# A change to a kernel

A Trainium2 kernel in Tile for eight cores. Each change is traced through the code before it is run; then its result is given, and at the end why.

## The inputs

From the reference program:

~~~python
kernel_name = 'mk_xattn_ffn_d1_seqx_r2_36c7b2'
~~~

The reference program's inputs, by name, type and shape, before any split over the cores:

~~~text
x: bfloat16 [32, 100, 512]
ctx_1024: bfloat16 [32, 722, 512]
L0_xattn_WQ: bfloat16 [512, 512]
L0_xattn_WK: bfloat16 [512, 512]
L0_xattn_WV: bfloat16 [512, 512]
L0_xattn_Wfc: bfloat16 [512, 512]
L0_xattn_bfc: bfloat16 [512]
L0_ffn_gate_w: bfloat16 [16, 512]
L0_ffn_Wg: bfloat16 [16, 1024, 512]
L0_ffn_Wu: bfloat16 [16, 1024, 512]
L0_ffn_Wd: bfloat16 [16, 512, 1024]
L0_ffn_Ws_g: bfloat16 [1024, 512]
L0_ffn_Ws_u: bfloat16 [1024, 512]
L0_ffn_Ws_d: bfloat16 [512, 1024]
~~~

## The kernel

This version passes the check below.

~~~python
import concourse.bass as bass
import concourse.tile as tile
from concourse import mybir
from concourse.masks import make_identity
BF = mybir.dt.bfloat16
F32 = mybir.dt.float32
ALU = mybir.AluOpType
ACT = mybir.ActivationFunctionType
AX = mybir.AxisListType.X
P = 128
NB = 4
T = 100
D = 512
DC = D // P
H = 16
DK = 32
E = 16
EL = 2
F = 1024
FC = F // P
CAP = 12
NT = NB * T
R = 8
SL = NB * CAP
NEG = -1e30
GROUP = [list(range(8))]
SEGS = [(0, 0, 0, 12, 0), (1, 0, 12, 4, 0), (1, 1, 0, 8, 4), (2, 1, 8, 8, 0), (2, 2, 0, 4, 8), (3, 2, 4, 12, 0)]
BLOCKS = {0: [0], 1: [0, 1], 2: [1, 2], 3: [2]}
def input_shard_spec():
    ax = ("core_a", "core_b", "hbm")
    return {
        "x": (ax, None, None),
        "ctx_1024": (ax, None, None),
        "L0_ffn_Wg": (ax, None, None),
        "L0_ffn_Wu": (ax, None, None),
        "L0_ffn_Wd": (ax, None, None),
    }
def kernel(tc, ins, outs):
    nc = tc.nc
    out = outs[0]
    x, ctx = ins["x"], ins["ctx_1024"]
    from contextlib import ExitStack
    es = ExitStack()
    with es:
        cp = es.enter_context(tc.tile_pool(name="const", bufs=1))
        wp = es.enter_context(tc.tile_pool(name="wts", bufs=1))
        ap = es.enter_context(tc.tile_pool(name="acts", bufs=1))
        sp = es.enter_context(tc.tile_pool(name="small", bufs=4))
        tp = es.enter_context(tc.tile_pool(name="tmp", bufs=3))
        att = ExitStack()
        aw = att.enter_context(tc.tile_pool(name="att", bufs=1))
        at = att.enter_context(tc.tile_pool(name="attmp", bufs=2))
        pp = es.enter_context(tc.tile_pool(name="ps", bufs=3, space=bass.MemoryType.PSUM))
        def ps(tag, shape, dt=F32):
            return pp.tile(shape, dt, name="ps_" + tag, tag=tag, bufs={"s": 3, "t": 2, "m": 3}[tag])
        xt = aw.tile([T, NB, D], BF, name="xt")
        ct = aw.tile([T, NB, D], BF, name="ct")
        for b in range(NB):
            nc.scalar.dma_start(out=xt[:, b, :], in_=x[b, :, :])
        for b in range(0, NB, 2):
            nc.sync.dma_start(out=ct[:, b:b + 2, :], in_=ctx[b:b + 2, 0:T, :].rearrange("b t d -> t b d"))
        def wload(name, src, rows, cols, wp=wp):
            t = wp.tile([P, cols // P, rows], BF, name=name)
            nc.sync.dma_start_transpose(out=t[:], in_=src)
            return t
        wk = wload("wk", ins["L0_xattn_WK"][:, :], D, D, aw)
        wq = wload("wq", ins["L0_xattn_WQ"][:, :], D, D, aw)
        wv = wload("wv", ins["L0_xattn_WV"][:, :], D, D, aw)
        wfc = wload("wfc", ins["L0_xattn_Wfc"][:, :], D, D, aw)
        wsg = wload("wsg", ins["L0_ffn_Ws_g"][:, :], F, D)
        wsu = wload("wsu", ins["L0_ffn_Ws_u"][:, :], F, D)
        wsd = wload("wsd", ins["L0_ffn_Ws_d"][:, :], D, F)
        wg, wu, wd = [], [], []
        for e in range(EL):
            wg.append(wload("wg%d" % e, ins["L0_ffn_Wg"][e, :, :], F, D))
            wu.append(wload("wu%d" % e, ins["L0_ffn_Wu"][e, :, :], F, D))
        for e in range(EL):
            wd.append(wload("wd%d" % e, ins["L0_ffn_Wd"][e, :, :], D, F))
        ident = cp.tile([P, P], BF, name="ident")
        make_identity(nc, ident[:])
        nhalf = cp.tile([T, NB], F32, name="nhalf")
        nc.gpsimd.memset(nhalf[:], -0.5)
        kz = aw.tile([P, DC, 4, NT], BF, name="kz")
        for o in range(DC):
            (nc.vector if o < 2 else nc.gpsimd).memset(kz[:, o, :, :].bitcast(F32), 0.0)
        bfc = cp.tile([T, D], BF, name="bfc")
        nc.gpsimd.dma_start(out=bfc[:], in_=ins["L0_xattn_bfc"][:].unsqueeze(0).to_broadcast([T, D]))
        gw = cp.tile([E, D], BF, name="gw")
        nc.gpsimd.dma_start(out=gw[:], in_=ins["L0_ffn_gate_w"][:, :])
        def stats(src, mv):
            st = sp.tile([T, 6], F32, name="st")
            nc.vector.bn_stats(st[:], src)
            nc.vector.bn_aggr(mv, st[:])
        def rstd_of(var, n):
            r = sp.tile([T, n], F32, name="rstd%d" % n)
            nc.gpsimd.tensor_scalar(r[:], var, 1e-5, None, op0=ALU.add)
            nc.gpsimd.tensor_tensor(r[:], r[:], nhalf[:, :n], op=ALU.pow)
            return r
        xT = aw.tile([P, DC, NT], BF, name="xT")
        cT = aw.tile([P, DC, NT], BF, name="cT")
        for b in range(NB):
            pc = ps("t", [P, DC, T], BF)
            for c in range(DC):
                nc.tensor.transpose(pc[:, c, :], ct[:, b, c * P:(c + 1) * P], ident[:T, :T])
            nc.scalar.copy(cT[:, :, b * T:(b + 1) * T], pc[:])
        mv1 = cp.tile([T, NB, 2], F32, name="mv1")
        rs1 = []
        for g in range(2):
            for b in (2 * g, 2 * g + 1):
                stats(xt[:, b, :], mv1[:, b, :])
            rs1.append(rstd_of(mv1[:, 2 * g:2 * g + 2, 1], 2))
        for b in range(NB):
            xn = at.tile([T, D], BF, name="xn")
            nc.vector.tensor_scalar(xn[:], xt[:, b, :], mv1[:, b, 0:1], rs1[b // 2][:, b % 2:b % 2 + 1],
                                    op0=ALU.subtract, op1=ALU.mult)
            px = ps("t", [P, DC, T], BF)
            for c in range(DC):
                nc.tensor.transpose(px[:, c, :], xn[:, c * P:(c + 1) * P], ident[:T, :T])
            nc.scalar.copy(xT[:, :, b * T:(b + 1) * T], px[:])
        qT = aw.tile([P, DC, NT], BF, name="qT")
        for o in range(DC):
            pk = ps("m", [P, NT])
            for c in range(DC):
                nc.tensor.matmul(pk[:], wk[:, c, o * P:(o + 1) * P], cT[:, c, :], start=c == 0, stop=c == DC - 1)
            for i in range(4):
                s = slice(32 * i, 32 * i + 32)
                if i % 2:
                    nc.scalar.copy(kz[s, o, i, :], pk[s, :])
                else:
                    nc.vector.tensor_copy(kz[s, o, i, :], pk[s, :])
        for o in range(DC):
            pq = ps("m", [P, NT])
            for c in range(DC):
                nc.tensor.matmul(pq[:], wq[:, c, o * P:(o + 1) * P], xT[:, c, :], start=c == 0, stop=c == DC - 1)
            nc.scalar.mul(qT[:, o, :], pq[:], DK ** -0.5)
        mask = cp.tile([T, 4, T], BF, name="mask")
        nc.gpsimd.memset(mask[:], 0.0)
        nc.gpsimd.affine_select(out=mask[:], in_=mask[:], compare_op=ALU.is_ge, fill=NEG, base=0,
                                pattern=[[0, 4], [-1, T]], channel_multiplier=1)
        va = aw.tile([T, NB, H, DK + 1], BF, name="va")
        nc.gpsimd.memset(va[:, :, :, DK:DK + 1], 1.0)
        identf = cp.tile([P, P], F32, name="identf")
        make_identity(nc, identf[:])
        xb = aw.tile([T, NB, D], F32, name="xb")
        for b in range(NB):
            nc.gpsimd.tensor_tensor(xb[:, b, :], xt[:, b, :], bfc[:], op=ALU.add)
        gwT = cp.tile([P, DC, E], F32, name="gwT")
        def v_proj(b):
            pv = ps("m", [T, D])
            for c in range(DC):
                nc.tensor.matmul(pv[:], cT[:, c, b * T:(b + 1) * T], wv[:, c, :], start=c == 0, stop=c == DC - 1)
            nc.vector.tensor_copy(va[:, b, :, 0:DK], pv[:].rearrange("p (h k) -> p h k", k=DK))
        x1 = ap.tile([T, NB, D], F32, name="x1")
        hh = ap.tile([T, NB, D], BF, name="hh")
        hT = ap.tile([P, DC, NT], BF, name="hT")
        lg = ap.tile([T, NB, E], F32, name="lg")
        pex, pTs, yns, h32s = {}, {}, {}, {}
        def st_a(b, os):
            bs = slice(b * T, (b + 1) * T)
            if os[0] == 0:
                pex[b] = at.tile([T, H, T], BF, name="pex")
            for o in os:
                s_ps = ps("s", [T, 4, T])
                nc.tensor.matmul(s_ps[:], ident[:T, :T], mask[:], start=True, stop=False)
                nc.tensor.matmul(s_ps[:], qT[:, o, bs], kz[:, o, :, bs], start=False, stop=True)
                nm = sp.tile([T, 4], F32, name="nm")
                nc.vector.tensor_reduce(nm[:], s_ps[:], axis=AX, op=ALU.max, negate=True)
                for i in range(4):
                    nc.scalar.activation(pex[b][:, 4 * o + i, :], s_ps[:, i, :], ACT.Exp, bias=nm[:, i:i + 1])
        def st_b(b, g):
            if g == 0:
                pTs[b] = at.tile([T, H, T], BF, name="pT")
            pt = ps("t", [T, 8, T], BF)
            for h in range(8):
                nc.tensor.transpose(pt[:, h, :], pex[b][:, 8 * g + h, :], ident[:T, :T])
            nc.vector.tensor_copy(pTs[b][:, 8 * g:8 * g + 8, :], pt[:])
        def st_c(b, g):
            if g == 0:
                yns[b] = at.tile([T, H, DK], BF, name="yn")
            py = ps("m", [T, 8, DK + 1])
            for h in range(8):
                nc.tensor.matmul(py[:, h, :], pTs[b][:, 8 * g + h, :], va[:, b, 8 * g + h, :], start=True, stop=True)
            ri = sp.tile([T, 8], F32, name="ri")
            nc.vector.reciprocal(ri[:], py[:, :, DK])
            nc.vector.tensor_tensor(yns[b][:, 8 * g:8 * g + 8, :], py[:, :, 0:DK],
                                    ri[:].unsqueeze(2).to_broadcast([T, 8, DK]), op=ALU.mult)
        yTs = {}
        def st_d0(b):
            pyT = ps("t", [P, DC, T], BF)
            ynf = yns[b][:].rearrange("p h k -> p (h k)")
            for c in range(DC):
                nc.tensor.transpose(pyT[:, c, :], ynf[:, c * P:(c + 1) * P], ident[:T, :T])
            yTs[b] = at.tile([P, DC, T], BF, name="yT")
            nc.scalar.copy(yTs[b][:], pyT[:])
        def st_d1(b):
            pf = ps("m", [T, D])
            for c in range(DC):
                nc.tensor.matmul(pf[:], yTs[b][:, c, :], wfc[:, c, :], start=c == 0, stop=c == DC - 1)
            nc.vector.tensor_tensor(x1[:, b, :], pf[:], xb[:, b, :], op=ALU.add)
            mv = sp.tile([T, 2], F32, name="mv")
            stats(x1[:, b, :], mv[:])
            r = rstd_of(mv[:, 1:2], 1)
            nb = sp.tile([T, 1], F32, name="nb")
            nc.vector.scalar_tensor_tensor(nb[:], mv[:, 0:1], -1.0, r[:], op0=ALU.mult, op1=ALU.mult)
            h32s[b] = at.tile([T, D], F32, name="h32")
            nc.scalar.activation(h32s[b][:], x1[:, b, :], ACT.Identity, bias=nb[:], scale=r[:])
            nc.gpsimd.tensor_copy(hh[:, b, :], h32s[b][:])
        def st_e(b):
            bs = slice(b * T, (b + 1) * T)
            ph = ps("t", [P, DC, T])
            for c in range(DC):
                nc.tensor.transpose(ph[:, c, :], h32s[b][:, c * P:(c + 1) * P], identf[:T, :T])
            hf = at.tile([P, DC, T], F32, name="hf")
            nc.scalar.copy(hf[:], ph[:])
            nc.vector.tensor_copy(hT[:, :, bs], ph[:])
            pgl = ps("m", [T, E])
            for c in range(DC):
                nc.tensor.matmul(pgl[:], hf[:, c, :], gwT[:, c, :], start=c == 0, stop=c == DC - 1)
            nc.vector.tensor_copy(lg[:, b, :], pgl[:])
        st_a(0, [0, 1, 2])
        v_proj(0)
        st_a(0, [3])
        v_proj(1)
        st_a(1, [0, 1])
        pg = ps("t", [P, DC, E], BF)
        for c in range(DC):
            nc.tensor.transpose(pg[:, c, :], gw[:, c * P:(c + 1) * P], ident[:E, :E])
        nc.vector.tensor_copy(gwT[:], pg[:])
        v_proj(2)
        v_proj(3)
        st_b(0, 0)
        st_a(1, [2, 3])
        st_b(0, 1)
        st_c(0, 0)
        st_c(0, 1)
        for b in range(NB):
            n = b + 1
            m = b + 2
            if m < NB:
                st_a(m, [0, 1])
            st_d0(b)
            if n < NB:
                st_b(n, 0)
            if m < NB:
                st_a(m, [2, 3])
            st_d1(b)
            if n < NB:
                st_b(n, 1)
                st_c(n, 0)
                st_c(n, 1)
            if b > 0:
                st_e(b - 1)
        st_e(NB - 1)
        ones = cp.tile([NB * E, T], F32, name="ones")
        nc.gpsimd.memset(ones[:], 1.0)
        jv = cp.tile([T, CAP], F32, name="jv")
        nc.gpsimd.iota(jv[:], pattern=[[1, CAP]], base=1, channel_multiplier=0, allow_small_or_imprecise_dtypes=True)
        wmat = ap.tile([T, NB, 2, EL, R, 16], BF, name="wmat")
        nc.gpsimd.memset(wmat[:].rearrange("p b k e r i -> p (b k e r i)").bitcast(F32), 0.0)
        m = sp.tile([T, NB], F32, name="m")
        nc.vector.tensor_reduce(m[:], lg[:], axis=AX, op=ALU.max)
        nc.vector.tensor_tensor(lg[:], lg[:], m[:].unsqueeze(2).to_broadcast([T, NB, E]), op=ALU.subtract)
        ex = ap.tile([T, NB, E], F32, name="ex")
        nc.scalar.activation(ex[:], lg[:], ACT.Exp)
        sm = sp.tile([T, NB], F32, name="sm")
        nc.vector.tensor_reduce(sm[:], ex[:], axis=AX, op=ALU.add)
        rs = sp.tile([T, NB], F32, name="rs")
        nc.vector.reciprocal(rs[:], sm[:])
        sc = ap.tile([T, NB, E], F32, name="sc")
        nc.vector.tensor_tensor(sc[:], ex[:], rs[:].unsqueeze(2).to_broadcast([T, NB, E]), op=ALU.mult)
        NE = NB * E
        pst = ps("m", [NE, T])
        nc.tensor.transpose(pst[:], sc[:].rearrange("p b e -> p (b e)"), identf[:T, :T])
        scT = ap.tile([NE, T], F32, name="scT")
        nc.vector.tensor_copy(scT[:], pst[:])
        m8a = sp.tile([NE, 8], F32, name="m8a")
        nc.vector.max(m8a[:], scT[:])
        sc2 = ap.tile([NE, T], F32, name="sc2")
        nc.vector.match_replace(sc2[:], m8a[:], scT[:], -1.0)
        m8b = sp.tile([NE, 8], F32, name="m8b")
        nc.vector.max(m8b[:], sc2[:])
        maskT = ap.tile([NE, T], F32, name="maskT")
        nc.vector.tensor_scalar(maskT[:], scT[:], m8b[:, 3:4], None, op0=ALU.is_ge)
        posT = ap.tile([NE, T], F32, name="posT")
        nc.vector.tensor_tensor_scan(posT[:], ones[:], maskT[:], 0.0, op0=ALU.mult, op1=ALU.add)
        mposT = ap.tile([NE, T], BF, name="mposT")
        nc.vector.tensor_tensor(mposT[:], posT[:], maskT[:], op=ALU.mult)
        pmp = ps("m", [T, NE], BF)
        nc.tensor.transpose(pmp[:], mposT[:], ident[:NE, :NE])
        mpos = ap.tile([T, NB, E], F32, name="mpos")
        nc.vector.tensor_copy(mpos[:].rearrange("p b e -> p (b e)"), pmp[:])
        oh = ap.tile([T, NB, E, CAP], BF, name="oh")
        for b in range(NB):
            nc.vector.tensor_tensor(oh[:, b, :, :], mpos[:, b, :].unsqueeze(2).to_broadcast([T, E, CAP]),
                                    jv[:].unsqueeze(1).to_broadcast([T, E, CAP]), op=ALU.is_equal)
        snd = ap.tile([P, R, EL, DC, NB, CAP], BF, name="snd")
        rcv = ap.tile([P, R, EL, DC, SL], BF, name="rcv")
        for b in range(NB):
            for c2 in range(2):
                pd = ps("t", [P, 2, E * CAP])
                for c in range(2):
                    cc_ = 2 * c2 + c
                    nc.tensor.matmul(pd[:, c, :], hh[:, b, cc_ * P:(cc_ + 1) * P],
                                     oh[:, b, :, :].rearrange("p e j -> p (e j)"), start=True, stop=True)
                dst = snd[:, :, :, 2 * c2:2 * c2 + 2, b, :].rearrange("p s e c j -> p c (s e) j")
                src = pd[:].rearrange("p c (s j) -> p c s j", j=CAP)
                if c2:
                    nc.scalar.copy(dst, src)
                else:
                    nc.vector.tensor_copy(dst, src)
        att.close()
        fp = es.enter_context(tc.tile_pool(name="ffn", bufs=1))
        eos = [fp.tile([P, EL, D], BF, name="eos%d" % k) for k in range(3)]
        eor = [fp.tile([P, EL, D], BF, name="eor%d" % k) for k in range(3)]
        fin = [fp.tile([T, D], BF, name="fin%d" % b) for b in range(NB)]
        gat = [fp.tile([T, R, D], BF, name="gat%d" % b) for b in range(NB)]
        shared = [rcv[:].rearrange("p r e c s -> p r (e c s)")] + [t[:] for t in eor] + [t[:] for t in gat]
        with tc.collective(replica_groups=GROUP, shared_outs=shared, sems=8) as cc:
            sem = list(cc.sems)
            inc = cc.remote_dma_broadcast_einops(
                rcv[:].rearrange("p r e c s -> p r (e c s)"), snd[:].rearrange("p r e c b j -> p r (e c b j)"),
                remote_sem=sem[0], rearrange="R p S f -> S p R f")
            cc.wait_inc(sem[0], 16, acquire=[rcv[:]])
            wT = ap.tile([P, EL, 6, T], BF, name="wT")
            blk = {}
            n = 0
            for b in range(NB):
                for kk, k in enumerate(BLOCKS[b]):
                    blk[(b, k)] = n
                    n += 1
            for (b, k, i0, ni, j0) in SEGS:
                kk = BLOCKS[b].index(k)
                for e in range(EL):
                    nc.gpsimd.tensor_tensor(
                        wmat[:, b, kk, e, :, i0:i0 + ni],
                        oh[:, b, :, j0:j0 + ni].rearrange("p (r e) j -> p e r j", e=EL)[:, e, :, :],
                        sc[:, b, :].rearrange("p (r e) -> p e r", e=EL)[:, e, :].unsqueeze(2).to_broadcast([T, R, ni]),
                        op=ALU.mult)
            def ffn_up(wgt, wut, rhs_of, n, hdst, split):
                for f in range(FC):
                    fs = slice(f * P, (f + 1) * P)
                    g_ps, u_ps = ps("s", [P, n]), ps("m", [P, n])
                    for c in range(DC):
                        nc.tensor.matmul(g_ps[:], wgt[:, c, fs], rhs_of(c), start=c == 0, stop=c == DC - 1)
                    for c in range(DC):
                        nc.tensor.matmul(u_ps[:], wut[:, c, fs], rhs_of(c), start=c == 0, stop=c == DC - 1)
                    ga = tp.tile([P, NT], BF, name="ga")
                    nc.scalar.activation(ga[:, :n], g_ps[:], ACT.Gelu)
                    if split:
                        nc.vector.tensor_tensor(
                            hdst[:, f, :, :, :].rearrange("p k r i -> p r k i"),
                            ga[:, :n].rearrange("p (r k i) -> p r k i", r=R, k=3),
                            u_ps[:].rearrange("p (r k i) -> p r k i", r=R, k=3), op=ALU.mult)
                    else:
                        nc.vector.tensor_tensor(hdst[:, f, :], ga[:, :n], u_ps[:], op=ALU.mult)
            hs = fp.tile([P, FC, NT], BF, name="hs")
            ffn_up(wsg, wsu, lambda c: hT[:, c, :], NT, hs, False)
            for e in range(EL):
                pw = ps("t", [P, 6, T], BF)
                for (b, k), n in blk.items():
                    kk = BLOCKS[b].index(k)
                    nc.tensor.transpose(pw[:, n, :], wmat[:, b, kk, e, :, :].rearrange("p r i -> p (r i)"), ident[:T, :T])
                nc.vector.tensor_copy(wT[:, e, :, :], pw[:])
            def shared_down(b, po, stop):
                for f in range(FC):
                    nc.tensor.matmul(po[:], hs[:, f, b * T:(b + 1) * T], wsd[:, f, :], start=f == 0, stop=stop and f == FC - 1)
            for b in range(2):
                po = ps("t", [T, D])
                shared_down(b, po, True)
                nc.vector.tensor_tensor(x1[:, b, :], po[:], x1[:, b, :], op=ALU.add)
            he = [fp.tile([P, FC, 3, R, 16], BF, name="he%d" % e) for e in range(EL)]
            for e in range(EL):
                ffn_up(wg[e], wu[e], lambda c: rcv[:, :, e, c, :], R * SL, he[e], True)
            for k in range(3):
                for e in range(EL):
                    pe2 = ps("t", [P, D])
                    for f in range(FC):
                        nc.tensor.matmul(pe2[:], he[e][:, f, k, :, :].rearrange("p r i -> p (r i)"), wd[e][:, f, :],
                                         start=f == 0, stop=f == FC - 1)
                    if e:
                        nc.scalar.copy(eos[k][:, e, :], pe2[:])
                    else:
                        nc.vector.tensor_copy(eos[k][:, e, :], pe2[:])
                cc.remote_dma_broadcast_einops(
                    eor[k][:].rearrange("p e d -> p (e d)"), eos[k][:].rearrange("p e d -> p (e d)"),
                    remote_sem=sem[1 + k], rearrange="R (S p) f -> S (R p) f")
                cc.wait_inc(sem[1 + k], 16, acquire=[eor[k][:]])
            ov = out.rearrange("(r b) t d -> b t r d", b=NB)
            pos = {}
            for b in (2, 3):
                pos[b] = ps("s", [T, D])
                shared_down(b, pos[b], False)
            for b in range(NB):
                if b < 2:
                    pos[b] = ps("m", [T, D])
                last = (BLOCKS[b][-1], EL - 1)
                first = (BLOCKS[b][0], 0)
                for k in BLOCKS[b]:
                    for e in range(EL):
                        nc.tensor.matmul(pos[b][:], wT[:, e, blk[(b, k)], :], eor[k][:, e, :],
                                         start=b < 2 and (k, e) == first, stop=(k, e) == last)
                nc.vector.tensor_tensor(fin[b][:], pos[b][:], x1[:, b, :], op=ALU.add)
                cc.remote_dma_broadcast_einops(gat[b][:], fin[b][:], remote_sem=sem[4 + b], repeat="R p f -> S p R f")
                cc.wait_inc(sem[4 + b], 16, acquire=[gat[b][:]])
                nc.sync.dma_start(out=ov[b], in_=gat[b][:])
~~~

## The check

Each version is built for the chip and then run in the instruction-level simulator with its race detector on. The run must end, and the outputs must be finite and agree with the reference within bounds. A version can fail by a data race, a semaphore race, a deadlock, NaN or inf, wrong values, a read of memory that it has not written, or a refusal by the build. The simulator fills memory that was never written with NaN and refuses most reads of bytes that still belong to an earlier tile. Tile gives a tile its slot at its first write; tiles of one tag take their slots in the order in which the code first writes them, while other ready work may be reordered; a deadlock over slots is found when the kernel is built. The race detector takes semaphore waits and drains, with what follows from them, as order. Queue order serves between TensorE's matmuls and transposes, except in the row-tile case below; on another engine it does not order a compute instruction's write after an earlier compute instruction's read, whatever the distance. It also counts as data races, when nothing orders them, two engines on one PSUM bank and 32-partition quadrant, reads included; two matmuls from different row tiles of one tiling mode into one bank and quadrant; and two Pool instructions in which different Q7 cores both read or both write the same 16 partitions, the cores being counted from each operand's start partition. A wait on an engine's compute instruction covers its earlier compute instructions. Most reads of SBUF or PSUM bytes last written under another tensor's name are refused, padding included.

## Change 1, to the kernel above

~~~diff
--- before.py
+++ after.py
@@ -10,6 +10,7 @@
 P = 128
 NB = 4
 T = 100
+TC = 112
 D = 512
 DC = D // P
 H = 16
@@ -52,21 +53,28 @@
         at = att.enter_context(tc.tile_pool(name="attmp", bufs=2))
         pp = es.enter_context(tc.tile_pool(name="ps", bufs=3, space=bass.MemoryType.PSUM))
         def ps(tag, shape, dt=F32):
-            return pp.tile(shape, dt, name="ps_" + tag, tag=tag, bufs={"s": 3, "t": 2, "m": 3}[tag])
+            return pp.tile(shape, dt, name="ps_" + tag, tag=tag, bufs={"s": 2, "t": 2, "m": 2, "d": 2}[tag])
         xt = aw.tile([T, NB, D], BF, name="xt")
-        ct = aw.tile([T, NB, D], BF, name="ct")
-        for b in range(NB):
-            nc.scalar.dma_start(out=xt[:, b, :], in_=x[b, :, :])
+        cT = aw.tile([P, DC, NB, TC], BF, name="cT")
         for b in range(0, NB, 2):
-            nc.sync.dma_start(out=ct[:, b:b + 2, :], in_=ctx[b:b + 2, 0:T, :].rearrange("b t d -> t b d"))
+            nc.scalar.dma_start(out=xt[:, b:b + 2, :], in_=x[b:b + 2, :, :].rearrange("b t d -> t b d"))
         def wload(name, src, rows, cols, wp=wp):
             t = wp.tile([P, cols // P, rows], BF, name=name)
             nc.sync.dma_start_transpose(out=t[:], in_=src)
             return t
         wk = wload("wk", ins["L0_xattn_WK"][:, :], D, D, aw)
+        for b in range(NB):
+            nc.sync.dma_start_transpose(out=cT[:, :, b, :], in_=ctx[b, 0:TC, :])
         wq = wload("wq", ins["L0_xattn_WQ"][:, :], D, D, aw)
         wv = wload("wv", ins["L0_xattn_WV"][:, :], D, D, aw)
+        bfc = cp.tile([T, D], BF, name="bfc")
+        nc.scalar.dma_start(out=bfc[:], in_=ins["L0_xattn_bfc"][:].unsqueeze(0).to_broadcast([T, D]))
+        bf4 = cp.tile([DC, P], BF, name="bf4")
+        nc.scalar.dma_start(out=bf4[:], in_=ins["L0_xattn_bfc"][:].rearrange("(c p) -> c p", p=P))
         wfc = wload("wfc", ins["L0_xattn_Wfc"][:, :], D, D, aw)
+        xrT = aw.tile([P, DC, NT], BF, name="xrT")
+        nc.sync.dma_start_transpose(out=xrT[:], in_=x[:, :, :].rearrange("b t d -> (b t) d"))
+        gwb = wload("gwb", ins["L0_ffn_gate_w"][:, :], E, D)
         wsg = wload("wsg", ins["L0_ffn_Ws_g"][:, :], F, D)
         wsu = wload("wsu", ins["L0_ffn_Ws_u"][:, :], F, D)
         wsd = wload("wsd", ins["L0_ffn_Ws_d"][:, :], D, F)
@@ -78,37 +86,37 @@
             wd.append(wload("wd%d" % e, ins["L0_ffn_Wd"][e, :, :], D, F))
         ident = cp.tile([P, P], BF, name="ident")
         make_identity(nc, ident[:])
+        mask = cp.tile([T, 4, T], BF, name="mask")
+        nc.gpsimd.memset(mask[:], 0.0)
+        nc.gpsimd.affine_select(out=mask[:], in_=mask[:], compare_op=ALU.is_ge, fill=NEG, base=0,
+                                pattern=[[0, 4], [-1, T]], channel_multiplier=1)
         nhalf = cp.tile([T, NB], F32, name="nhalf")
-        nc.gpsimd.memset(nhalf[:], -0.5)
-        kz = aw.tile([P, DC, 4, NT], BF, name="kz")
-        for o in range(DC):
-            (nc.vector if o < 2 else nc.gpsimd).memset(kz[:, o, :, :].bitcast(F32), 0.0)
-        bfc = cp.tile([T, D], BF, name="bfc")
-        nc.gpsimd.dma_start(out=bfc[:], in_=ins["L0_xattn_bfc"][:].unsqueeze(0).to_broadcast([T, D]))
-        gw = cp.tile([E, D], BF, name="gw")
-        nc.gpsimd.dma_start(out=gw[:], in_=ins["L0_ffn_gate_w"][:, :])
+        nc.vector.memset(nhalf[:], -0.5)
+        onesP = cp.tile([P, T], F32, name="onesP")
+        nc.vector.memset(onesP[:], 1.0)
         def stats(src, mv):
             st = sp.tile([T, 6], F32, name="st")
             nc.vector.bn_stats(st[:], src)
             nc.vector.bn_aggr(mv, st[:])
         def rstd_of(var, n):
             r = sp.tile([T, n], F32, name="rstd%d" % n)
-            nc.gpsimd.tensor_scalar(r[:], var, 1e-5, None, op0=ALU.add)
+            nc.vector.tensor_scalar(r[:], var, 1e-5, None, op0=ALU.add)
             nc.gpsimd.tensor_tensor(r[:], r[:], nhalf[:, :n], op=ALU.pow)
             return r
+        kT = aw.tile([P, DC, NT], BF, name="kT")
+        qT = aw.tile([P, DC, NT], BF, name="qT")
         xT = aw.tile([P, DC, NT], BF, name="xT")
-        cT = aw.tile([P, DC, NT], BF, name="cT")
-        for b in range(NB):
-            pc = ps("t", [P, DC, T], BF)
-            for c in range(DC):
-                nc.tensor.transpose(pc[:, c, :], ct[:, b, c * P:(c + 1) * P], ident[:T, :T])
-            nc.scalar.copy(cT[:, :, b * T:(b + 1) * T], pc[:])
         mv1 = cp.tile([T, NB, 2], F32, name="mv1")
         rs1 = []
         for g in range(2):
             for b in (2 * g, 2 * g + 1):
                 stats(xt[:, b, :], mv1[:, b, :])
             rs1.append(rstd_of(mv1[:, 2 * g:2 * g + 2, 1], 2))
+        for o in range(DC):
+            pk = ps("m", [P, NB, T])
+            for c in range(DC):
+                nc.tensor.matmul(pk[:], wk[:, c, o * P:(o + 1) * P], cT[:, c, :, 0:T], start=c == 0, stop=c == DC - 1)
+            nc.scalar.copy(kT[:, o, :], pk[:].rearrange("p b t -> p (b t)"))
         for b in range(NB):
             xn = at.tile([T, D], BF, name="xn")
             nc.vector.tensor_scalar(xn[:], xt[:, b, :], mv1[:, b, 0:1], rs1[b // 2][:, b % 2:b % 2 + 1],
@@ -116,57 +124,45 @@
             px = ps("t", [P, DC, T], BF)
             for c in range(DC):
                 nc.tensor.transpose(px[:, c, :], xn[:, c * P:(c + 1) * P], ident[:T, :T])
-            nc.scalar.copy(xT[:, :, b * T:(b + 1) * T], px[:])
-        qT = aw.tile([P, DC, NT], BF, name="qT")
-        for o in range(DC):
-            pk = ps("m", [P, NT])
-            for c in range(DC):
-                nc.tensor.matmul(pk[:], wk[:, c, o * P:(o + 1) * P], cT[:, c, :], start=c == 0, stop=c == DC - 1)
-            for i in range(4):
-                s = slice(32 * i, 32 * i + 32)
-                if i % 2:
-                    nc.scalar.copy(kz[s, o, i, :], pk[s, :])
-                else:
-                    nc.vector.tensor_copy(kz[s, o, i, :], pk[s, :])
+            nc.vector.tensor_copy(xT[:, :, b * T:(b + 1) * T], px[:])
         for o in range(DC):
             pq = ps("m", [P, NT])
             for c in range(DC):
                 nc.tensor.matmul(pq[:], wq[:, c, o * P:(o + 1) * P], xT[:, c, :], start=c == 0, stop=c == DC - 1)
             nc.scalar.mul(qT[:, o, :], pq[:], DK ** -0.5)
-        mask = cp.tile([T, 4, T], BF, name="mask")
-        nc.gpsimd.memset(mask[:], 0.0)
-        nc.gpsimd.affine_select(out=mask[:], in_=mask[:], compare_op=ALU.is_ge, fill=NEG, base=0,
-                                pattern=[[0, 4], [-1, T]], channel_multiplier=1)
         va = aw.tile([T, NB, H, DK + 1], BF, name="va")
         nc.gpsimd.memset(va[:, :, :, DK:DK + 1], 1.0)
         identf = cp.tile([P, P], F32, name="identf")
         make_identity(nc, identf[:])
         xb = aw.tile([T, NB, D], F32, name="xb")
-        for b in range(NB):
-            nc.gpsimd.tensor_tensor(xb[:, b, :], xt[:, b, :], bfc[:], op=ALU.add)
+        xTb = aw.tile([P, DC, NT], F32, name="xTb")
         gwT = cp.tile([P, DC, E], F32, name="gwT")
-        def v_proj(b):
-            pv = ps("m", [T, D])
-            for c in range(DC):
-                nc.tensor.matmul(pv[:], cT[:, c, b * T:(b + 1) * T], wv[:, c, :], start=c == 0, stop=c == DC - 1)
-            nc.vector.tensor_copy(va[:, b, :, 0:DK], pv[:].rearrange("p (h k) -> p h k", k=DK))
+        nc.gpsimd.tensor_copy(gwT[:], gwb[:])
+        gsum = cp.tile([T, E], F32, name="gsum")
+        bcol = cp.tile([P, DC], F32, name="bcol")
         x1 = ap.tile([T, NB, D], F32, name="x1")
         hh = ap.tile([T, NB, D], BF, name="hh")
         hT = ap.tile([P, DC, NT], BF, name="hT")
         lg = ap.tile([T, NB, E], F32, name="lg")
-        pex, pTs, yns, h32s = {}, {}, {}, {}
-        def st_a(b, os):
+        pex, pTs, yns, yTs, zs, rsb = {}, {}, {}, {}, {}, {}
+        def st_v(b):
+            pv = ps("m", [T, D])
+            for c in range(DC):
+                nc.tensor.matmul(pv[:], cT[:, c, b, 0:T], wv[:, c, :], start=c == 0, stop=c == DC - 1)
+            nc.scalar.copy(va[:, b, :, 0:DK], pv[:].rearrange("p (h k) -> p h k", k=DK))
+        def st_a(b, o):
             bs = slice(b * T, (b + 1) * T)
-            if os[0] == 0:
+            if o == 0:
                 pex[b] = at.tile([T, H, T], BF, name="pex")
-            for o in os:
-                s_ps = ps("s", [T, 4, T])
-                nc.tensor.matmul(s_ps[:], ident[:T, :T], mask[:], start=True, stop=False)
-                nc.tensor.matmul(s_ps[:], qT[:, o, bs], kz[:, o, :, bs], start=False, stop=True)
-                nm = sp.tile([T, 4], F32, name="nm")
-                nc.vector.tensor_reduce(nm[:], s_ps[:], axis=AX, op=ALU.max, negate=True)
-                for i in range(4):
-                    nc.scalar.activation(pex[b][:, 4 * o + i, :], s_ps[:, i, :], ACT.Exp, bias=nm[:, i:i + 1])
+            s_ps = ps("s", [T, 4, T])
+            nc.tensor.matmul(s_ps[:], ident[:T, :T], mask[:], start=True, stop=False)
+            for i in range(4):
+                hs_ = slice(32 * i, 32 * i + 32)
+                nc.tensor.matmul(s_ps[:, i, :], qT[hs_, o, bs], kT[hs_, o, bs], start=False, stop=i == 3)
+            nm = sp.tile([T, 4], F32, name="nm")
+            nc.vector.tensor_reduce(nm[:], s_ps[:], axis=AX, op=ALU.max, negate=True)
+            for i in range(4):
+                nc.scalar.activation(pex[b][:, 4 * o + i, :], s_ps[:, i, :], ACT.Exp, bias=nm[:, i:i + 1])
         def st_b(b, g):
             if g == 0:
                 pTs[b] = at.tile([T, H, T], BF, name="pT")
@@ -184,73 +180,77 @@
             nc.vector.reciprocal(ri[:], py[:, :, DK])
             nc.vector.tensor_tensor(yns[b][:, 8 * g:8 * g + 8, :], py[:, :, 0:DK],
                                     ri[:].unsqueeze(2).to_broadcast([T, 8, DK]), op=ALU.mult)
-        yTs = {}
         def st_d0(b):
-            pyT = ps("t", [P, DC, T], BF)
+            pyT = ps("d", [P, DC, T], BF)
             ynf = yns[b][:].rearrange("p h k -> p (h k)")
             for c in range(DC):
                 nc.tensor.transpose(pyT[:, c, :], ynf[:, c * P:(c + 1) * P], ident[:T, :T])
             yTs[b] = at.tile([P, DC, T], BF, name="yT")
             nc.scalar.copy(yTs[b][:], pyT[:])
         def st_d1(b):
-            pf = ps("m", [T, D])
+            bs = slice(b * T, (b + 1) * T)
+            pf = ps("d", [T, D])
             for c in range(DC):
                 nc.tensor.matmul(pf[:], yTs[b][:, c, :], wfc[:, c, :], start=c == 0, stop=c == DC - 1)
             nc.vector.tensor_tensor(x1[:, b, :], pf[:], xb[:, b, :], op=ALU.add)
             mv = sp.tile([T, 2], F32, name="mv")
             stats(x1[:, b, :], mv[:])
             r = rstd_of(mv[:, 1:2], 1)
+            pxT = ps("d", [P, DC, T])
+            for o in range(DC):
+                for c in range(DC):
+                    nc.tensor.matmul(pxT[:, o, :], wfc[:, c, o * P:(o + 1) * P], yTs[b][:, c, :],
+                                     start=c == 0, stop=c == DC - 1)
+            x1T = at.tile([P, DC, T], F32, name="x1T")
+            nc.vector.tensor_tensor(x1T[:], pxT[:], xTb[:, :, bs], op=ALU.add)
             nb = sp.tile([T, 1], F32, name="nb")
             nc.vector.scalar_tensor_tensor(nb[:], mv[:, 0:1], -1.0, r[:], op0=ALU.mult, op1=ALU.mult)
-            h32s[b] = at.tile([T, D], F32, name="h32")
-            nc.scalar.activation(h32s[b][:], x1[:, b, :], ACT.Identity, bias=nb[:], scale=r[:])
-            nc.gpsimd.tensor_copy(hh[:, b, :], h32s[b][:])
+            nc.scalar.activation(hh[:, b, :], x1[:, b, :], ACT.Identity, bias=nb[:], scale=r[:])
+            zs[b], rsb[b] = x1T, (r, nb)
         def st_e(b):
             bs = slice(b * T, (b + 1) * T)
-            ph = ps("t", [P, DC, T])
-            for c in range(DC):
-                nc.tensor.transpose(ph[:, c, :], h32s[b][:, c * P:(c + 1) * P], identf[:T, :T])
-            hf = at.tile([P, DC, T], F32, name="hf")
-            nc.scalar.copy(hf[:], ph[:])
-            nc.vector.tensor_copy(hT[:, :, bs], ph[:])
-            pgl = ps("m", [T, E])
-            for c in range(DC):
-                nc.tensor.matmul(pgl[:], hf[:, c, :], gwT[:, c, :], start=c == 0, stop=c == DC - 1)
-            nc.vector.tensor_copy(lg[:, b, :], pgl[:])
-        st_a(0, [0, 1, 2])
-        v_proj(0)
-        st_a(0, [3])
-        v_proj(1)
-        st_a(1, [0, 1])
-        pg = ps("t", [P, DC, E], BF)
-        for c in range(DC):
-            nc.tensor.transpose(pg[:, c, :], gw[:, c * P:(c + 1) * P], ident[:E, :E])
-        nc.vector.tensor_copy(gwT[:], pg[:])
-        v_proj(2)
-        v_proj(3)
-        st_b(0, 0)
-        st_a(1, [2, 3])
-        st_b(0, 1)
-        st_c(0, 0)
-        st_c(0, 1)
+            pgl = ps("d", [T, E])
+            for c in range(DC):
+                nc.tensor.matmul(pgl[:], zs[b][:, c, :], gwT[:, c, :], start=c == 0, stop=c == DC - 1)
+            r, nb = rsb[b]
+            gm = sp.tile([T, E], F32, name="gm")
+            nc.vector.tensor_scalar(gm[:], gsum[:], nb[:], None, op0=ALU.mult)
+            nc.vector.scalar_tensor_tensor(lg[:, b, :], pgl[:], r[:], gm[:], op0=ALU.mult, op1=ALU.add)
+            ph = ps("d", [P, DC, T], BF)
+            for c in range(DC):
+                nc.tensor.transpose(ph[:, c, :], hh[:, b, c * P:(c + 1) * P], ident[:T, :T])
+            nc.scalar.copy(hT[:, :, bs], ph[:])
+        def st_g():
+            pc = ps("t", [P, DC], BF)
+            nc.tensor.transpose(pc[:], bf4[:], ident[:DC, :DC])
+            nc.vector.tensor_copy(bcol[:], pc[:])
+            pg = ps("m", [T, E])
+            for c in range(DC):
+                nc.tensor.matmul(pg[:], onesP[:], gwT[:, c, :], start=c == 0, stop=c == DC - 1)
+            nc.vector.tensor_copy(gsum[:], pg[:])
+            for b in range(NB):
+                nc.gpsimd.tensor_tensor(xb[:, b, :], xt[:, b, :], bfc[:], op=ALU.add)
+            for c in range(DC):
+                nc.gpsimd.tensor_scalar(xTb[:, c, :], xrT[:, c, :], bcol[:, c:c + 1], None, op0=ALU.add)
+        st_a(0, 0)
+        st_v(0)
+        st_a(0, 1)
+        st_v(1)
+        steps = {}
         for b in range(NB):
-            n = b + 1
-            m = b + 2
-            if m < NB:
-                st_a(m, [0, 1])
-            st_d0(b)
-            if n < NB:
-                st_b(n, 0)
-            if m < NB:
-                st_a(m, [2, 3])
-            st_d1(b)
-            if n < NB:
-                st_b(n, 1)
-                st_c(n, 0)
-                st_c(n, 1)
-            if b > 0:
-                st_e(b - 1)
-        st_e(NB - 1)
+            h = 2 * b
+            for off, fn in ((0, lambda b=b: (st_a(b, 0), st_a(b, 1))), (1, lambda b=b: (st_a(b, 2), st_a(b, 3))),
+                            (1, lambda b=b: st_b(b, 0)), (2, lambda b=b: (st_c(b, 0), st_b(b, 1))),
+                            (3, lambda b=b: (st_c(b, 1), st_d0(b))), (4, lambda b=b: st_d1(b)),
+                            (5, lambda b=b: st_e(b))):
+                steps.setdefault(h + off, []).append((off, fn))
+        steps[0] = []
+        steps[1].append((3, lambda: st_v(2)))
+        steps[2].append((3, lambda: st_v(3)))
+        steps[2].append((2, st_g))
+        for h in sorted(steps):
+            for off, fn in sorted(steps[h], key=lambda p: -p[0]):
+                fn()
         ones = cp.tile([NB * E, T], F32, name="ones")
         nc.gpsimd.memset(ones[:], 1.0)
         jv = cp.tile([T, CAP], F32, name="jv")
~~~

### Trace

Step 1. Hunks in order.
- `TC = 112` is new.
- `ps` goes to tags s/t/m/d with two slots each. `ct` goes, and `cT` becomes [P, DC, NB, TC], loaded by DMA transposes on sync.
- `xt` comes in two DMAs. `bfc` and `bf4` load on scalar. `xrT` and `gwb` are transposed loads.
- `mask` moves up. `kz` with its memsets and `gw` go. `onesP` is new, `nhalf` is memset on vector, and `rstd_of` adds on vector.
- `kT` replaces `kz`, with one copy per `o`.
- `xTb`, `gsum` and `bcol` are new; `gwT` is cast from `gwb`.
- `st_v` replaces `v_proj`. `st_a` takes one `o` and issues four K=32 matmuls.
- `st_d0`, `st_d1` and `st_e` use tag d. `st_d1` adds `pxT` and `x1T`. `st_e` forms logits from unnormalised `x1T`. `st_g` is new.
- A step table replaces the hand-written schedule.

Step 2. PSUM slots. Is there room, and can a tag deadlock? 2+2+2+2 = 8 slots, one bank each, which is exactly the eight banks. `pk` [P, 4, 100] in fp32 is 1600 bytes, and `pxT` and `s_ps` are the same. At the end, `pos[2]` and `pos[3]` hold both s slots, but the last `ffn_up` has been written by then and nothing writes s afterwards; `pos[0]` and `pos[1]` use m. In `st_d1`, `pf` is read by the `x1` add and `pxT` by the `x1T` add, so each d slot is released without needing a later d tile. No cycle appears.

Step 3. Transposed loads. Are shapes and alignment legal? `ctx[b, 0:TC, :]` has 112 = 7·16 rows, and a `cT` row block is 224 bytes = 7·32. `xrT` takes 400 = 25·16 rows, 800 = 25·32 bytes. `gwb` takes 16 rows, 32 bytes. The dtype is two-byte. All transposes are issued from `nc.sync`, so there is a single transposing stream; the scalar-queue loads are plain copies. Reads use `cT[:, c, :, 0:T]`, every byte of which was written by the four loads. These places are sound.

Step 4. Space. `ct` (4096 bytes), `kz` (12800), `h32` (two slots of 2048) and `hf` (two of 1600) go. `kT` 3200, `xrT` 3200, `xTb` 6400, `x1T` 3200 and small tiles arrive. The total does not grow.

Step 5. The schedule table. Does any read precede its producer? The prologue issues `st_a(0, 0)`, `st_v(0)`, `st_a(0, 1)`, `st_v(1)`, and `steps[0] = []` drops the duplicate.
- Step 1 sorts to `st_v(2)`, then `st_a(0, 2)`, `st_a(0, 3)`, `st_b(0, 0)`.
- Step 2: `st_v(3)`, `st_c(0, 0)`, `st_b(0, 1)`, `st_g`, then `st_a(1, 0)`, `st_a(1, 1)`.
- Step 4: `st_d1(0)` comes first and reads `xb` and `xTb`, which `st_g` wrote in step 2.
- Step 5: `st_d0(1)` and `st_e(0)` are both present, the larger offset first; `gsum` is set.
- Last, for b=3, `st_d1(3)` falls in step 10 and `st_e(3)` in step 11.

The lambdas bind `b=b`. `pex` has two slots: `pex[2]` is first written in step 4, after `st_b(0, 1)` in step 2. The order holds.

Step 6. The logits algebra. With `nb` = -mean·r, `lg` = r·(x1·gw) + nb·gsum, where `gsum` is the column sum of `gwT` from `onesP`. `x1T` = `pxT` + (x + bfc), with `bcol` the per-partition bias obtained by transposing `bf4` [4, 128] into [128, 4]. This equals the normalised logit up to fp32 rounding. In `pxT` each `o` group finishes before the next `start`; that start clears bits, not the data already summed, and no earlier group adds again. Values hold.

Step 7. The new score matmuls. The lines are:

`nc.tensor.matmul(s_ps[:], ident[:T, :T], mask[:], start=True, stop=False)`
`nc.tensor.matmul(s_ps[:, i, :], qT[hs_, o, bs], kT[hs_, o, bs], start=False, stop=i == 3)`

Are the accumulation bits right? The mask matmul with `start=True` clears the bank over four quadrants and sets bits on columns 0 to 399. Each later matmul names columns 100·i to 100·i+99 and adds once. The numbers would be right if the writes were serial.

Step 8. Are they serial? At i=0, `hs_` is partitions 0 to 31; at i=1, 32 to 63; at i=2, 64 to 95; at i=3, 96 to 127. The Trainium skill's TensorE page derives the row tile from the operands' start partition in SBUF, so the four matmuls sit at row tiles 0, 32, 64 and 96 of one tiling mode (32 rows by the full column span, since M = 100). It adds that matmuls in distinct row groups run concurrently, about 4 ns apart.

All four outputs cover partitions 0 to 99 of the same `s_ps` tile. That tile is 1600 bytes in one 2 KiB bank, so each touches all four quadrants of that bank. The columns are disjoint, but the Trainium skill's PSUM page states that two TensorE writes from different row tiles of one tiling mode into one bank and quadrant raise a collision, and leaves software to synchronise them.

Step 9. Does anything order i=0 before i=1? No instruction of another engine stands between them: the loop is four bare matmuls, with `tensor_reduce` only after the last. Between two TensorE instructions Tile relies on queue order and adds no wait. The stated check takes queue order on TensorE except across row tiles, which is this case. The old code read `qT[:, o, bs]` against a zero-padded `kz`, one K=128 matmul, and so had no row tiles; that guard is what the change removed.

Step 10. Remaining places. `st_g`'s transpose of `bf4` has K=4, but it is one instruction on its own t tile. The Pool work in `st_g` starts each operand at partition 0, so each core keeps its own partitions. `rstd_of` crosses from vector to gpsimd through `r`, a dependency Tile tracks. `gwT` is written by the gpsimd copy before `st_g` and `st_e` read it. Start partition 96 is among the permitted tile positions, so a build refusal on that account is not indicated.

Step 11. Weighing. Slots, space, loads, schedule and algebra close. The fault of steps 8 and 9 is present on every schedule, first in `st_a(0, 0)`: four unordered row-tile matmuls into one bank and quadrant. The forecast is a PSUM data race reported there, ahead of any comparison of values.

Verdict before the run: it fails with a data race (chance of passing: 4 in 100).

### Result

The version failed with a data race.

~~~text
concourse.bass_interp.WorkerRaceCondition: Worker process crashed during simulation: 1 (exit code 1), 2 (exit code 1), 3 (exit code 1), 4 (exit code 1), 5 (exit code 1), 6 (exit code 1), 7 (exit code 1), 8 (exit code 1)
Worker 1 raised bass_rust.PsumBankConflict: PSUM bank conflict (core 0): PE WRITE(ps_s_294) and the earlier PE WRITE(ps_s_294) both use PSUM bank 4, partitions 0-31, and nothing orders them: the earlier instruction is PE instruction #102 and engine PE is only synchronized with PE instructions through #84. PSUM collision: two Tensor Engine matmuls from different row tiles (stationary operands at SBUF partitions 0 and 32, tiling mode 32x128) write the same PSUM bank quadrant (partitions 0-99 and 0-99) without ordering. The PE array runs different row tiles of one tiling mode concurrently; on trn [cut]
Prior Instruction I-296 :  PE Matmult out=[dt.float32@ps_s_294_set:[[400, 100], [1, 100]]] in=[dt.bfloat16@kT_174_set:[[1600, 32], [1, 100]], dt.bfloat16@qT_175_set:[[1600, 32], [1, 100]]] start_tensor_calc=False stop_tensor_calc=False tile_size=(32, 128) tile_position=(0, 0) ldweights=False  layer=timed_kernel
Current Instruction I-297 :  PE Matmult out=[dt.float32@ps_s_294_set+100:[[400, 100], [1, 100]]] in=[dt.bfloat16@kT_174_set+51200:[[1600, 32], [1, 100]], dt.bfloat16@qT_175_set+51200:[[1600, 32], [1, 100]]] start_tensor_calc=False stop_tensor_calc=False tile_size=(32, 128) tile_position=(32, 0) ldweights=False  layer=timed_kernel
Prior Instruction Traceback:
File "kernel.py", line 235, in kernel
st_a(0, 0)
File "kernel.py", line 161, in st_a
nc.tensor.matmul(s_ps[:, i, :], qT[hs_, o, bs], kT[hs_, o, bs], start=False, stop=i == 3)
~~~

## Trying a fix

Steps 8 and 9 found this fault. I-296 and I-297 are the i=0 and i=1 score matmuls of `st_a(0, 0)`: tile positions (0, 0) and (32, 0), mode 32x128, both into `ps_s_294`, bank 4. Giving each score tile one row tile and looping over `o` leaves only queue-ordered writes.

~~~diff
--- before.py
+++ after.py
@@ -151,17 +151,17 @@
                 nc.tensor.matmul(pv[:], cT[:, c, b, 0:T], wv[:, c, :], start=c == 0, stop=c == DC - 1)
             nc.scalar.copy(va[:, b, :, 0:DK], pv[:].rearrange("p (h k) -> p h k", k=DK))
-        def st_a(b, o):
+        def st_a(b, i):
             bs = slice(b * T, (b + 1) * T)
-            if o == 0:
+            hs_ = slice(32 * i, 32 * i + 32)
+            if i == 0:
                 pex[b] = at.tile([T, H, T], BF, name="pex")
             s_ps = ps("s", [T, 4, T])
             nc.tensor.matmul(s_ps[:], ident[:T, :T], mask[:], start=True, stop=False)
-            for i in range(4):
-                hs_ = slice(32 * i, 32 * i + 32)
-                nc.tensor.matmul(s_ps[:, i, :], qT[hs_, o, bs], kT[hs_, o, bs], start=False, stop=i == 3)
+            for o in range(DC):
+                nc.tensor.matmul(s_ps[:, o, :], qT[hs_, o, bs], kT[hs_, o, bs], start=False, stop=o == DC - 1)
             nm = sp.tile([T, 4], F32, name="nm")
             nc.vector.tensor_reduce(nm[:], s_ps[:], axis=AX, op=ALU.max, negate=True)
-            for i in range(4):
-                nc.scalar.activation(pex[b][:, 4 * o + i, :], s_ps[:, i, :], ACT.Exp, bias=nm[:, i:i + 1])
+            for o in range(DC):
+                nc.scalar.activation(pex[b][:, 4 * o + i, :], s_ps[:, o, :], ACT.Exp, bias=nm[:, o:o + 1])
         def st_b(b, g):
             if g == 0:
~~~

Each `s_ps` now takes one row tile; a reused slot waits for the reduce and exps, which follow its earlier matmuls. `st_b(b, 0)` now needs all four groups, and the step table already issues them first. Mask columns and head index `4 * o + i` still match, and no space is added. The remaining risk is a fault hidden behind the early crash, such as a race elsewhere or router logits whose rounding changes a selection. Chance of passing: 83 in 100.

The patched version passed the check.

The run confirms that `st_a` with one row tile per score tile passes, including the permuted use of `s_ps`; the patched version was not run on a chip. The patch cures the fault, adding no wait and keeping `kT` and the K=32 matmuls. It gives up overlap of row tiles inside one score tile, and `st_b(b, 0)` now depends on all four groups instead of two. The code shows no other place to mend. No hunk was tested alone.

## Why change 1 failed

The rule that decides the case is in the Trainium skill's PSUM page and in the check: TensorE writes from different row tiles of one tiling mode into one bank and quadrant need explicit ordering, and neither disjoint columns nor queue order supplies it. Before the change, the zero-padded `kz` kept each score product one K=128 matmul, with no row tiles to order.

A chip would report it too: the PSUM page measured error 1004 at four or more fp32 columns per matmul, and these write 100.

The trace in hindsight. The forecast was right, and steps 8 and 9 decided it. The listing in step 4 is incomplete, since `cT` also grows from 3200 to 3584 bytes and `gw` (1024) also goes, but its conclusion stands: per partition, the listed removals are 4096 + 12800 + 4096 + 3200 = 24192 bytes, while `kT` 3200, `xrT` 3200, `xTb` 6400, the two `x1T` slots (3200 together) and the growth of `cT` (384) add 16384. The pass of the patched version supports the slot, schedule and logits checks of steps 2, 5 and 6. For `st_b(b, 0)` the order in step 5 now matters more: the table issues all four `st_a` groups of a batch before it.

To carry over. When a full-K matmul is split into partition slices of its operands, check whether slices in different row tiles of one tiling mode write one PSUM bank and quadrant with nothing ordering them; disjoint columns and TensorE queue order do not make that safe.
